# A change to a kernel

A Trainium2 kernel in raw Bass. Each change is traced through the code before it is run; then its result is given, and at the end why.

## The inputs

From the reference program:

~~~python
kernel_name = 'mk_lm_tower_d2_tok_ids256_r4_881ea7'
~~~

The reference program's inputs, by name, type and shape:

~~~text
x: int32 [16, 128]
L0_tok_emb: float32 [64, 128]
L0_tok_W_upd: float32 [128, 128]
L0_tok_b_upd: float32 [128]
L0_tok_W_f: float32 [128, 128]
L0_tok_b_f: float32 [128]
L0_tok_decay_param: float32 [1]
L0_tok_norm_g: float32 [128]
L0_tok_norm_b: float32 [128]
L0_tok_cms_ln_g: float32 [4, 128]
L0_tok_cms_ln_b: float32 [4, 128]
L0_tok_cms_W1: float32 [4, 128, 512]
L0_tok_cms_b1: float32 [4, 512]
L0_tok_cms_W2: float32 [4, 512, 128]
L0_tok_cms_b2: float32 [4, 128]
L0_tok_head_W: float32 [128, 64]
L0_tok_head_b: float32 [64]
L0_attn_slow_W: float32 [1296, 64]
L0_attn_out_W: float32 [64, 256]
L0_attn_ln_g: float32 [64]
L0_attn_ln_b: float32 [64]
L0_ffn_Wr: float32 [64, 8]
L0_ffn_br: float32 [8]
L0_ffn_W1: float32 [8, 64, 128]
L0_ffn_b1: float32 [8, 128]
L0_ffn_W2: float32 [8, 128, 64]
L0_ffn_b2: float32 [8, 64]
L0_ffn_gamma: float32 [64]
L0_ffn_beta: float32 [64]
L1_attn_Wqk: float32 [128, 64]
L1_attn_Wv: float32 [64, 64]
L1_attn_Wpos: float32 [8, 3]
L1_attn_bpos: float32 [8]
L1_attn_Wproj: float32 [64, 64]
L1_attn_bproj: float32 [64]
L1_attn_gating: float32 [8]
L1_ffn_gamma: float32 [64]
L1_ffn_beta: float32 [64]
L1_ffn_Wr: float32 [64, 8]
L1_ffn_br: float32 [8]
L1_ffn_W1: float32 [8, 64, 128]
L1_ffn_b1: float32 [8, 128]
L1_ffn_W2: float32 [8, 128, 64]
L1_ffn_b2: float32 [8, 64]
~~~

## The kernel

This version passes the check below. Parts that the changes do not touch are left out, as marked.

~~~python
from contextlib import ExitStack
import concourse.bass as bass
from concourse import mybir
ALU = mybir.AluOpType
ACT = mybir.ActivationFunctionType
F32 = mybir.dt.float32
I32 = mybir.dt.int32
AX_X = mybir.AxisListType.X
EPS = 1e-5
P = 128
T = 16
DT = 128
NL = 4
VOC = 64
D = 64
NH, DH = 8, 32
HB = NH * DH
E, FF = 8, 128
HD = D // NH
CH = 4
NC = T // CH
NU = NL * NC
N = T * P
GB = 8
NG = P // GB
# ... lines 26 to 28 left out
NS = 4
NW = 7
ROWS = [("norm_g", DT), ("norm_b", DT), ("b2", NL * DT), ("b_upd", DT), ("b_f", DT), ("head_b", VOC), ("decay", 1),
# ... lines 32 to 43 left out
        self.eng, self.sem, self.n = eng, sem, 0
# ... lines 45 to 47 left out
    def settle(self):
        self.eng.wait_ge(self.sem, self.n)
# ... lines 50 to 64 left out
def helds_of(t):
    return [(i, r0, r1) for i, (x, r0, r1) in enumerate(HELDS) if x == t]
def unit(w):
    return divmod(w, NC)
def build(nc, a):
    ROW, NROW = offsets(ROWS)
    COL, NCOL = offsets(COLS)
    with ExitStack() as ctx:
# ... lines 73 to 76 left out
        bank = [ctx.enter_context(nc.psum_tensor(f"bank{i}", [P, 512], F32)) for i in range(8)]
        rows = sb("rows", [P, NROW])
        cols = sb("cols", [P, NCOL])
        ident = sb("ident", [P, P])
        ones = sb("ones", [P, P])
# ... lines 82 to 84 left out
        WA = sb("weights", [P, 2 * NL * 4 * DT])
# ... lines 86 to 88 left out
        w1f = WA[:, 0:NL * 4 * DT]
        w2f = WA[:, NL * 4 * DT:2 * NL * 4 * DT]
# ... lines 91 to 95 left out
        SX = sb("sx", [P, 5 * HB + 2 * NH + 1024 + T * D])
        sloww = SX[:, 0:5 * HB + 2 * NH]
        xa = SX[:, 1296:2320].rearrange("p (k n) -> p k n", k=2)
        outw = sb("outw", [P, 2, D])
        wr = [sb(f"wr_{k}", [P, E]) for k in range(2)]
        def row(name, n=None, parts=P):
            lo, hi = ROW[name]
            return rows[0:parts, lo:hi]
        def col(name, k=0, parts=P):
            lo = COL[name][0]
# ... lines 106 to 108 left out
        XS = sb("xs", [P, T * DT + 1024 + 192])
        X = XS[:, 0:T * DT].rearrange("p (t d) -> p t d", t=T)
        stats = sb("stats", [P, 4, CH, 6])
        mv = sb("mv", [P, 4, CH, 2])
        rstd = sb("rstd", [P, 4, CH])
        xT = XS[:, T * DT:T * DT + 1024].rearrange("p (k n) -> p k n", k=2)
        G = sb("G", [P, 8, 512])
        decay = sb("decay", [P, 4])
# ... lines 117 to 144 left out
        smallv = sb("smallv", [P, 8, 32])
# ... lines 146 to 149 left out
        tok = KKf[:, 0:N].bitcast(I32)
# ... lines 151 to 155 left out
        emb, utab, embf = (RKf[0:VOC, DT * k:DT * k + DT] for k in range(3))
        embT = RKf[:, 3 * DT:3 * DT + VOC]
        wupd, wf = (RKf[:, DT * k:DT * k + DT] for k in (4, 5))
        UVf = UV[:].rearrange("p t n h -> p (t n h)")
        xn_tok = UVf[:, 4096:5120].rearrange("p (k t d) -> p k t d", k=2, t=CH)
# ... lines 161 to 169 left out
        sexp = KKf[:, 0:2048].rearrange("p (k h n) -> p k h n", k=2, h=NH)
# ... lines 171 to 173 left out
        pick = ident[:].rearrange("p (h k) -> p h k", k=32)[:, :, 0:HD + 1]
# ... lines 175 to 179 left out
        smax = RKf[:, 1408:1408 + 2 * NH].rearrange("p (k h) -> p k h", k=2)
# ... lines 181 to 189 left out
        m16 = sb("m16", [P, T])
        m4 = sb("m4", [P, NH // 2])
        lower = sb("lower", [P, E, E])
# ... lines 193 to 213 stand in the diff
        block = ctx.enter_context(nc.Block())
        LN = [("norm", 0), ("norm", 1), ("tok", 0), ("norm", 2), ("tok", 1), ("norm", 3), ("tok", 2), ("tok", 3)]
        LN += [("tok", w) for w in range(NC, NU)]
# ... lines 217 to 220 left out
        LNI = {k: i for i, k in enumerate(LN)}
# ... lines 222 to 241 left out
        def rstd_pool(pool, ch, key, n):
# ... lines 243 to 247 left out
            pool.tensor_tensor(rstd[:, k, 0:n], rstd[:, k, 0:n], neghalf[:, 0:n], ALU.pow).then_inc(s["ln_rstd"], 1)
        def rstd_twice(pool, ch, key, n):
# ... lines 250 to 252 left out
            ch(pool.tensor_scalar(rstd[:, k, 0:n], mv[:, k, 0:n, 1], 1.0 + EPS, EPS * EPS, ALU.mult, ALU.add))
            ch.settle()
            pool.tensor_tensor(rstd[:, k, 0:n], rstd[:, k, 0:n], neghalf[:, 0:n], ALU.pow).then_inc(s["ln_rstd"], 1)
        def norm_stats(dve, ch, key, tiles):
            i = LNI[key]
# ... lines 258 to 261 left out
            for j in range(len(tiles)):
                last = dve.bn_aggr(mv[:, k, j, :], stats[:, k, j, :])
# ... lines 264 to 266 left out
        def norm_apply(dve, key, tiles, outs):
            i = LNI[key]
            k = i % 4
            dve.wait_ge(s["ln_var"], i + 1)
            dve.wait_ge(s["ln_rstd"], i + 1)
            for j, (x, o) in enumerate(zip(tiles, outs)):
                last = dve.tensor_scalar(o, x, mv[:, k, j, 0:1], rstd[:, k, j:j + 1], ALU.subtract, ALU.mult)
            return last
        def relay(eng, g, j):
# ... lines 276 to 295 stand in the diff
            for t, n in ((w1, "w1"), (w2, "w2"), (headw[:], "headw")):
                sp.dma_start(t, a[n]).then_inc(s["load_mlp"], 16)
            sp.dma_start(sloww[0:D], a["sloww"]).then_inc(s["load_attn"], 16)
            sp.dma_start(outw[:], a["outw"]).then_inc(s["load_attn"], 16)
            for k in range(2):
                sp.dma_start(wr[k][0:D], a[f"wr_{k}"]).then_inc(s["load_experts"], 16)
# ... lines 302 to 308 stand in the diff
            for k in range(2):
                for t, n in ((ew1[k][0:D], "ew1"), (ew2[k][:], "ew2"), (eb2[k][:], "eb2")):
                    sp.dma_start(t, a[f"{n}_{k}"]).then_inc(s["load_experts"], 16)
            for t, n in ((wq[:, 0:D], "wq"), (wq[:, D:P], "wq"), (wk[:, 0:D], "wk"), (wk[:, D:P], "wk"),
                         (wv[0:D], "wv"), (wproj[0:D], "wproj")):
                sp.dma_start(t, a[n]).then_inc(s["load_experts"], 16)
            for c in range(NC - 1):
                sp.wait_ge(s["sum_done"], 2 * c + 2)
                sp.dma_start(a["out"][:, CH * c:CH * c + CH, :], H[:, CH * c:CH * c + CH, :]).then_inc(s["stored"], 16)
            sp.wait_ge(s["sum_done"], T // 2 - 1)
            sp.dma_start(a["out"][:, T - CH:T - 2, :], H[:, T - CH:T - 2, :]).then_inc(s["stored"], 16)
            sp.wait_ge(s["out_done"], 1)
            sp.dma_start(a["out"][:, T - 2:, :], H[:, T - 2:, :]).then_inc(s["stored"], 16)
            sp.wait_ge(s["stored"], 16 * (NC + 1))
        @block.gpsimd
        def _(pool):
            ch = Chain(pool, s["pool_chain"])
            ch(pool.memset(ident[:], 0.0))
            ch(pool.memset(ones[:], 1.0))
# ... lines 328 to 345 left out
            pool.wait_ge(s["load_rows"], 48)
# ... lines 347 to 355 left out
            def prepare(w):
# ... lines 357 to 361 left out
                pool.tensor_tensor(xb_tok[:, c], X[:, CH * c:CH * c + CH, :],
                                   b2[:, i, :].unsqueeze(1).broadcast_to([P, CH, DT]), ALU.add).then_inc(s["xb_ready"], 1)
            def row_scale(t):
# ... lines 365 to 368 left out
                pool.tensor_tensor(uv, uv, bsum[:, t].rearrange("p k h -> p (k h)").unsqueeze(2)
                                   .broadcast_to([P, 2 * NH, DH]), ALU.mult).then_inc(s["row_ready"], 1)
            def held(t):
                row_scale(t)
                ch.settle()
                for i, r0, r1_ in helds_of(t):
                    R = r1_ - r0
                    if i >= 4:
                        pool.wait_ge(s["held_mm"], i - 3)
                    pool.wait_ge(s["upd_done"], r1_)
                    out = PH[:, i % 4, 0:2 * HB * R].rearrange("p (r g j) -> p r g j", r=R, j=DH)
                    u = UV[:, r0:r1_].rearrange("p r n (h j) -> p r (n h) j", j=DH)
                    co = C[:, t, 0:2 * NH, r0:r1_].rearrange("p c r -> p r c").unsqueeze(3)\
                        .broadcast_to([P, R, 2 * NH, DH])
                    pool.tensor_tensor(out, u, co, ALU.mult).then_inc(s["held_p"], 1)
            def queries(t):
                part = queries_of(t)
                if part:
                    cq = C[:, t, 2 * NH:KD * NH, 0:t + 1]
                    pool.wait_ge(s["query_row"], t + 1)
                    ch(pool.tensor_tensor(cq, cq, rsum[:, t, 2, :].unsqueeze(2).broadcast_to([P, NH, t + 1]), ALU.mult))
                    ch.settle()
                for i, r0, r1_ in part:
# ... lines 392 to 394 left out
                    pool.wait_ge(s["upd_done"], r1_)
                    out = PQ[:, i % 4, 0:HB * R].rearrange("p (r h j) -> p r h j", r=R, h=NH)
                    u = UV[:, r0:r1_, 0].rearrange("p r (h j) -> p r h j", h=NH)
                    co = C[:, t, 2 * NH:KD * NH, r0:r1_].rearrange("p c r -> p r c").unsqueeze(3)\
                        .broadcast_to([P, R, NH, DH])
                    pool.tensor_tensor(out, u, co, ALU.mult).then_inc(s["query_p"], 1)
            rstd_pool(pool, ch, ("norm", 0), CH)
            affine(0)
# ... lines 403 to 409 stand in the diff
            pool.wait_ge(s["x_mm"], NC)
            for k in range(6):
                last = pool.memset(feat[k][:, :, T, :], 1.0)
# ... lines 413 to 418 left out
                ch(pool.memset(w[D:P], 0.0))
            pool.memset(sloww[D:P], 0.0).then_inc(s["pad"], 1)
            pool.wait_ge(s["pad"], 1)
# ... lines 422 to 427 stand in the diff
            for c in range(NC):
                k = LNI[("a", c)] % 4
                r = slice(CH * c, CH * c + CH)
                full = [P, CH, D]
                once = smallv[:, c, 0:CH]
                ch(pool.tensor_scalar(once, mv[:, k, :, 1], EPS, None, ALU.add))
                ch.settle()
                ch(pool.tensor_tensor(once, once, neghalf[:, 0:CH], ALU.pow))
                ch(pool.tensor_tensor(XN[:, r, :], H[:, r, :], mv[:, k, :, 0].unsqueeze(2).broadcast_to(full), ALU.subtract))
                ch.settle()
                ch(pool.tensor_tensor(XN[:, r, :], XN[:, r, :], once.unsqueeze(2).broadcast_to(full), ALU.mult))
                ch.settle()
                pool.wait_ge(s["a_norm"], c + 1)
                pool.tensor_tensor(H[:, r, :], H[:, r, :], XN[:, r, :], ALU.add).then_inc(s["a_hx"], 1)
            pool.wait_ge(s["a_hx"], NC)
# ... lines 443 to 449 stand in the diff
            pool.wait_ge(s["sums_done"], 1)
            row_scale(0)
            for t in range(1, T):
                if t == CH:
# ... lines 454 to 466 stand in the diff
            for c in range(NC):
                rstd_pool(pool, ch, ("f0", c), CH)
            pool.wait_ge(s["x_norm"], NC)
            for k in range(2):
                pool.tensor_tensor(b2x[:, k], eb2[k][:].unsqueeze(1).broadcast_to([P, T, D]),
                                   m16[:].unsqueeze(2).broadcast_to([P, T, D]), ALU.mult).then_inc(s["b2x_ready"], 1)
# ... lines 473 to 476 left out
            pool.tensor_tensor(rel2, rel, rel, ALU.mult).then_inc(s["p_rel"], 1)
            def weighted(r):
                for t in r:
                    if t >= NW:
                        pool.wait_ge(s["x_down"], t - NW + 1)
                    pool.tensor_tensor(w2w[:, t % NW], ew2[0][:], wts[:, t].unsqueeze(2).broadcast_to([P, E, D]),
                                       ALU.mult).then_inc(s["w2w_ready"], 1)
            def second_norm(c):
                rstd_pool(pool, ch, ("d", c), CH)
                r = slice(CH * c, CH * c + CH)
                pool.wait_ge(s["d_norm"], c + 1)
                pool.tensor_tensor(H[:, r, :], H[:, r, :], row("bproj").unsqueeze(1).broadcast_to([P, CH, D]),
# ... lines 489 to 491 left out
            for c in range(NC):
# ... lines 493 to 497 left out
                ch(pool.tensor_tensor(yb, yb, row("gamma0").unsqueeze(1).broadcast_to([P, CH, D]), ALU.mult))
                ch.settle()
                ch(pool.tensor_tensor(yb, yb, row("beta0").unsqueeze(1).broadcast_to([P, CH, D]), ALU.add))
# ... lines 501 to 513 left out
                    ch.settle()
                h = H[:, 2 * p:2 * p + 2, :]
                pool.tensor_tensor(h, h, y[:, :, 0], ALU.add).then_inc(s["sum_done"], 1)
# ... lines 517 to 523 stand in the diff
                act.wait_ge(s["tok_T"], w + 1)
                if w >= 2:
                    act.wait_ge(s["tok_up"], 4 * (w - 1))
                act.activation(xT[:, w % 2, :], bank[0][:], ACT.Identity, bias=col("ln_b", i),
                               scale=col("ln_g", i)).then_inc(s["tok_hT"], 1)
            def gelus(w):
                i, c = unit(w)
                for f in range(4):
# ... lines 532 to 534 left out
                    act.activation(G[:, 4 * (w % 2) + f, :], up_bank(f)[:], ACT.Gelu,
                                   bias=col("b1", 4 * i + f)).then_inc(s["tok_gelu"], 1)
            def head(c):
# ... lines 538 to 542 left out
                act.activation(xT[:, c % 2, :], bank[0][:], ACT.Copy).then_inc(s["head_xT"], 1)
            def normalised(c):
                act.wait_ge(s["a_T"], c + 1)
                act.activation(oG[0:D, 512 * c:512 * c + 512].rearrange("p (g t b) -> p t g b", g=NG, t=CH),
                               bank[0][0:D, :].rearrange("p (t b g) -> p t g b", t=CH, g=NG), ACT.Identity,
                               bias=col("aln_b", parts=D), scale=col("aln_g", parts=D)).then_inc(s["a_oG"], 1)
                act.activation(oT[0:D, 512 * c:512 * c + 512], bank[0][0:D, :], ACT.Identity, bias=col("aln_b", parts=D),
                               scale=col("aln_g", parts=D)).then_inc(s["a_oT"], 1)
# ... lines 551 to 557 left out
            def save_values(t):
                act.wait_ge(s["uv_mm"], t + 1)
                act.activation(UV[:, t].rearrange("p n h -> p (n h)"), uv_bank(t)[:], ACT.Copy).then_inc(s["uv_saved"], 1)
            def read_keys(t):
                act.wait_ge(s["rk_sub"], t + 1)
                act.activation(RK[:, t, :], kdd[:, t % 2, :], ACT.Exp).then_inc(s["rk_exp"], 1)
            def turned_keys(c, n):
                act.wait_ge(s["rk_T"], 2 * c + n + 1)
                act.activation(feat[4 + n][:, :, CH * c:CH * c + CH, :].rearrange("p g t b -> p t g b"),
                               bank[7][:].rearrange("p (t b g) -> p t g b", t=CH, g=NG), ACT.Copy)                    .then_inc(s["rk_turned"], 1)
            def grams(g):
                for k in range(2):
                    for j in range(2):
                        h = 4 * k + j
                        act.wait_ge(s["gram_mm"], NH * g + h + 1)
                        if g >= NS:
                            relayed(act, g % NS, g // NS)
                        if g == NS - 1:
                            act.wait_ge(s["a_hx"], NC)
                        act.activation(stage[g % NS][:, :, h::NH, :].rearrange("p b k s -> p k b s"),
                                       bank[h][:, 0:KD * GB * SL].rearrange("p (k s b) -> p k b s", k=KD, s=SL),
                                       ACT.Copy).then_inc(s["gram_act"], 1)
            def held_out(t):
                act.wait_ge(s["held_mm"], helds_of(t)[-1][0] + 1)
                if t >= 2:
                    act.wait_ge(s["held_T"], t - 1)
                act.activation(accT[:], held_sum[:], ACT.Copy).then_inc(s["held_saved"], 1)
            def state(t):
                act.wait_ge(s["read_mm"], reads_of("rec", t)[-1][0] + 1)
                if t >= 2:
                    act.wait_ge(s["o_mm"], t - 1)
                act.activation(hsT[:, t % 2, :], h_bank(t)[:, 0:HB], ACT.Copy).then_inc(s["hs_saved"], 1)
            def exponentials(t):
# ... lines 591 to 598 stand in the diff
                if w + 1 < NU:
                    evict_T(w + 1)
            for c in range(1, NC):
# ... lines 602 to 622 left out
            bt = beta[:].rearrange("p t n h -> p (t n h)")
            act.activation(bt, bt, ACT.Exp, scale=-1.0).then_inc(s["beta_exp"], 1)
            for n in range(2):
# ... lines 626 to 631 stand in the diff
                    exponentials(t)
                if t and t + 1 < T:
                    held_out(t + 1)
                state(t)
            def experts(k, c):
# ... lines 637 to 641 left out
                if k == 0:
                    act.activation(dst, src, ACT.Copy).then_inc(s["x_xT"], 1)
                else:
                    act.activation(dst, src, ACT.Identity, bias=col("beta1", parts=D),
                                   scale=col("gamma1", parts=D)).then_inc(s["x_xT"], 1)
            def expert_gelus(k, c, e0=0, e1_=E):
                x = NC * k + c
                for e in range(e0, e1_):
# ... lines 650 to 652 left out
                    act.activation(G2[x % 2][:, e, :], bank[2 + e % 2][:], ACT.Gelu,
                                   bias=col(f"eb1{k}", e)).then_inc(s["x_gelu"], 1)
            act.wait_ge(s["mean_mm"], 1)
            act.activation(meanT[:], bank[7][0:D, 0:T], ACT.Copy, scale=1.0 / P).then_inc(s["mean_ready"], 1)
            experts(0, 0)
            for j in range(3):
                act.wait_ge(s["r_sub"], j + 1)
                act.activation(rsel[0:T, j, :], rsel[0:T, j, :], ACT.Exp).then_inc(s["r_exp"], 1)
# ... lines 661 to 663 left out
            act.activation(wtsT[:], bank[7][:, 256:384], ACT.Copy).then_inc(s["wT_ready"], 1)
            experts(0, 1)
            for c in range(NC):
# ... lines 667 to 670 left out
                if c == 1:
                    act.wait_ge(s["p_sub"], 1)
                    act.activation(plog, plog, ACT.Exp).then_inc(s["p_exp"], 1)
                    act.activation(gate[:, 0, :], row("gating"), ACT.Exp, scale=-1.0).then_inc(s["gate_exp"], 1)
# ... lines 675 to 678 left out
            def take_x(c):
                act.wait_ge(s["d_T"], c + 1)
                if c:
                    act.wait_ge(s["d_v"], c)
                act.activation(xa[0:D, 0, :], bank[0][0:D, :], ACT.Copy).then_inc(s["d_xT"], 1)
            def queries(c, h0, h1):
                act.wait_ge(s["d_q"], c + 1)
                for h in range(h0, h1):
                    act.activation(qd[c % 2][:, h, :], bank[1][:], ACT.Copy,
                                   scale=m4[:, h:h + 1]).then_inc(s["d_qd"], 1)
            def take_keys(c):
                act.wait_ge(s["d_k"], c + 1)
                act.activation(kz[c % 2], bank[0][:], ACT.Copy).then_inc(s["d_kcopy"], 1)
            def take_values(c):
                act.wait_ge(s["d_v"], c + 1)
                act.activation(vaug[c % 2][:, :, :, 0:HD], bank[1][:, 0:CH * D].rearrange("p (t h d) -> p t h d", t=CH, h=NH),
                               ACT.Copy).then_inc(s["d_vcopy"], 1)
            def take_attended(c):
                act.wait_ge(s["at_T"], c + 1)
                act.activation(xa[0:D, 1, :], bank[0][0:D, :], ACT.Copy).then_inc(s["at_xT"], 1)
            def take_positions(c):
                act.wait_ge(s["pos_mm"], c + 1)
                if c:
                    act.wait_ge(s["comb_done"], c)
                act.activation(att2.rearrange("p t (h d) -> p t h d", h=NH),
                               bank[1][:, 0:CH * D].rearrange("p (h t d) -> p t h d", h=NH, t=CH),
                               ACT.Copy).then_inc(s["pos_saved"], 1)
            def save_values_T(p):
                act.wait_ge(s["av_mm"], 2 * p + 2)
                if p >= 2:
                    act.wait_ge(s["av_back"], p - 1)
                act.activation(avT[:, p % 2, :], bank[6][:], ACT.Copy).then_inc(s["av_saved"], 1)
            def take_turned(t):
                for g in range(2):
                    act.wait_ge(s["s_T"], 2 * t + g + 1)
                    if t >= 2:
                        act.wait_ge(s["av_mm"], t - 1)
                    act.activation(pexp[:, t % 2, 4 * g:4 * g + 4, :].rearrange("p h n -> p (h n)"), bank[4 + g][:],
                                   ACT.Copy).then_inc(s["p_ready"], 1)
# ... lines 718 to 722 left out
            for t in range(T):
                c, j = divmod(t, CH)
                if t:
                    take_turned(t - 1)
# ... lines 727 to 737 stand in the diff
                    take_positions(c - 1)
                if j == 3 and c and t < T - 1:
                    take_attended(c - 1)
# ... lines 741 to 750 left out
            def save_weights(h):
                act.wait_ge(s["wT_mm"], 2 + h)
                r = slice(D * h, D * h + D)
                act.activation(wtsT[r, :], bank[6][r, 0:P], ACT.Copy).then_inc(s["wT_ready"], 1)
            def router_exp(h):
                act.wait_ge(s["rl_read"], 1 + h)
                r = rsel[:, 8 * h:8 * h + 8, :]
                act.activation(r, r, ACT.Exp).then_inc(s["rl_exp"], 1)
# ... lines 759 to 773 left out
            expert_gelus(1, 2)
            save_weights(1)
            expert_gelus(1, 3)
# ... lines 777 to 783 stand in the diff
                pe.wait_ge(s["onehot_ready"], c + 1)
                if c >= 2:
                    pe.wait_ge(s["mem_ready"], c - 1)
                mm(bank[4 + c % 2][:], utab[:], onehot[:, 512 * c:512 * c + 512],
                   start=True, stop=True).then_inc(s["u_mm"], 1)
            def embed(c):
                pe.wait_ge(s["mem_ready"], c + 1)
                if c == 0:
                    pe.wait_ge(s["tables_ready"], 2)
                    pe.wait_ge(s["load_emb"], 32)
# ... lines 794 to 797 left out
                for j in range(CH):
                    mm(o[j], onehot[:, t[j]], embf[:], start=(j == 0), stop=False, skip_group_check=True)
                for j in range(CH):
# ... lines 801 to 807 stand in the diff
                    last = nc.tensor.transpose(bank[0][:, P * j:P * j + P], xn_tok[:, w % 2, j, :], ident[:])
                last.then_inc(s["tok_T"], 1)
            def up(w):
# ... lines 811 to 1064 left out
            def bias(k):
# ... lines 1066 to 1070 left out
            pe.wait_ge(s["load_experts"], 16 * 14)
            pe.wait_ge(s["pad"], 2)
# ... lines 1073 to 1077 left out
            mm(bank[7][0:T, 96:96 + E], ones[0:T, 0:T], rout[0:T, 0, :], start=True, stop=True).then_inc(s["load_mm"], 1)
# ... lines 1079 to 1086 left out
            bias(0)
# ... lines 1088 to 1103 left out
            def scores(t):
                n = slice(P * (t % CH), P * (t % CH) + P)
                q_, k_ = qd[t // CH % 2], kz[t // CH % 2]
                if t % CH == 0:
                    pe.wait_ge(s["d_qd"], NH // 2 * (t // CH + 1))
# ... lines 1109 to 1115 stand in the diff
                low.then_inc(s["s_mm0"], 1)
                high.then_inc(s["s_mm1"], 1)
            def turn_scores(t):
                pe.wait_ge(s["s_exp"], t + 1)
                for g in range(2):
                    if t:
                        pe.wait_ge(s["p_ready"], 2 * (t - 1) + g + 1)
                    for j in range(4):
                        last = tr(bank[4 + g][:, P * j:P * j + P], sexp[:, t % 2, 4 * g + j, :], ident[:])
                    last.then_inc(s["s_T"], 1)
            def values(t):
                pe.wait_ge(s["p_ready"], 2 * t + 2)
                j = t % CH
                if j == 0:
                    pe.wait_ge(s["d_vcopy"], t // CH + 1)
                if t and t % 2 == 0:
                    pe.wait_ge(s["av_saved"], t // 2)
# ... lines 1133 to 1136 left out
                last.then_inc(s["av_mm"], 1)
            def values_back(p):
                pe.wait_ge(s["av_saved"], p + 1)
# ... lines 1140 to 1146 left out
                last.then_inc(s["av_back"], 1)
            def turn_input(c):
                pe.wait_ge(s["d_norm"], c + 1)
                if c:
                    pe.wait_ge(s["d_kcopy"], c)
# ... lines 1152 to 1155 left out
                last.then_inc(s["d_T"], 1)
            def project_qk(c):
                pe.wait_ge(s["d_xT"], c + 1)
# ... lines 1159 to 1276 left out
        def _(dve):
            ch = Chain(dve, s["dve_chain"])
            dve.wait_ge(s["consts"], 1)
            def one_hot(c):
# ... lines 1281 to 1283 left out
                dve.tensor_scalar(onehot[:, r], tok[0:VOC, r], iota_f[0:VOC, 0:1], None, ALU.is_equal)\
                    .then_inc(s["onehot_ready"], 1)
            def keeps(c):
                r = slice(512 * c, 512 * c + 512)
                ch(dve.tensor_scalar(keep[:, r], tok[:, r], 0.0, decay[:, 2:3], ALU.is_equal, ALU.max))
                ch.settle()
                ch(dve.memset(keep[:, r].rearrange("p (t q) -> p t q", t=CH)[:, :, 0], 0.0))
# ... lines 1291 to 1297 stand in the diff
            dve.wait_ge(s["decay_exp"], 1)
            ch(dve.tensor_scalar(decay[:, 1:2], decay[:, 0:1], 1.0, None, ALU.add))
            ch.settle()
            ch(dve.reciprocal(decay[:, 2:3], decay[:, 1:2]))
            ch.settle()
            keeps(0)
            dve.wait_ge(s["load_emb"], 32)
            dve.tensor_tensor(embf[:], emb[:], row("b_f", parts=VOC), ALU.add).then_inc(s["tables_ready"], 1)
            def memory(c):
                dve.wait_ge(s["u_mm"], c + 1)
                dve.tensor_tensor_scan(memT[:, 512 * c:512 * c + 512], keep[:, 512 * c:512 * c + 512],
                                       bank[4 + c % 2][:], 0.0, ALU.mult, ALU.add).then_inc(s["mem_ready"], 1)
            def first_tiles(c):
                return [embed_bank(c)[:, DT * j:DT * j + DT] for j in range(CH)]
            def first_stats(c):
                dve.wait_ge(s["x_mm"], c + 1)
                norm_stats(dve, ch, ("norm", c), first_tiles(c))
            def first_apply(c):
                norm_apply(dve, ("norm", c), first_tiles(c), [xtmp[:, CH * c + j, :] for j in range(CH)])\
                    .then_inc(s["norm_scaled"], 1)
            def unit_tiles(w):
                i, c = unit(w)
                return [X[:, CH * c + j, :] for j in range(CH)]
            def unit_stats(w):
                i, c = unit(w)
                if i == 0:
                    dve.wait_ge(s["norm_done"], c + 1)
                else:
                    dve.wait_ge(s["tok_add"], w - NC + 1)
                norm_stats(dve, ch, ("tok", w), unit_tiles(w))
            def unit_norm(w):
                if w >= 2:
                    dve.wait_ge(s["tok_T"], w - 1)
                norm_apply(dve, ("tok", w), unit_tiles(w), [xn_tok[:, w % 2, j, :] for j in range(CH)])\
                    .then_inc(s["tok_norm"], 1)
# ... lines 1333 to 1384 left out
            def sums(t0, t1):
                r = slice(t0, t1)
                ch(dve.reciprocal(rsum[:, r].rearrange("p t k h -> p t (k h)"), C[:, r, :, T]))
                ch.settle()
                ch(dve.tensor_tensor(bsum[:, r], beta[:, r], rsum[:, r, 0:2, :], ALU.mult))
                ch.settle()
                dve.tensor_tensor(bsum2[:, r], bsum[:, r], rsum[:, r, 0:2, :], ALU.mult).then_inc(s["sums_done"], 1)
# ... lines 1392 to 1401 left out
                    dve.tensor_tensor(uv, uv, held_back[:], ALU.subtract).then_inc(s["upd_done"], 1)
                else:
                    dve.tensor_copy(smallv[:, 6, 0:1], rsum[:, 0, 0, 0:1]).then_inc(s["upd_done"], 1)
# ... lines 1405 to 1421 left out
            def read_coefficients(t):
# ... lines 1423 to 1435 left out
                sums = ch.n
# ... lines 1437 to 1453 left out
            def next_query(t):
                update(t)
                dve.wait_ge(s["upd_done"], t + 1)
# ... lines 1457 to 1487 left out
            first_stats(0)
            one_hot(3)
            keeps(3)
# ... lines 1491 to 1504 stand in the diff
                    unit_stats(w + NC)
                    unit_norm(w + NC)
            add(NU - 3)
# ... lines 1508 to 1533 left out
            ch(dve.reciprocal(beta[:], beta[:]))
            for g in range(NG):
                grams(g)
            dve.wait_ge(s["gram_act"], 4 * NG)
# ... lines 1538 to 1545 stand in the diff
            sub, mul, plus = ALU.subtract, ALU.mult, ALU.add
            tt = dve.tensor_tensor
            for k in range(2):
                ch(dve.memset(vaug[k][:, :, :, HD:HD + 1], 1.0))
                ch(dve.memset(vaug[k][:, :, :, HD + 1:], 0.0))
            dve.wait_ge(s["masks"], 2)
            tt(m4[:], m16[:, 0:4], m16[:, 12:16], plus).then_inc(s["m4_ready"], 1)
            dve.wait_ge(s["pad"], 1)
# ... lines 1554 to 1556 left out
            def rank2(x, sel, n, parts):
                shape = [parts, n, E, E]
                own, other = x.unsqueeze(3).broadcast_to(shape), x.unsqueeze(2).broadcast_to(shape)
                a_, b_ = (c[0:parts, 0:n * E * E].rearrange("p (t e f) -> p t e f", t=n, e=E) for c in (cmp1, cmp2))
                ch(tt(a_, other, own, ALU.is_gt))
                ch(tt(b_, other, own, ALU.is_equal))
                ch.settle()
                ch(tt(b_, b_, lower[0:parts].unsqueeze(1).broadcast_to(shape), mul))
                ch.settle()
                ch(tt(a_, a_, b_, plus))
                ch.settle()
                ch(dve.tensor_reduce(sel, a_, AX_X, plus))
# ... lines 1569 to 1571 left out
            def small_softmax(x, j, out):
# ... lines 1573 to 1575 left out
                dve.tensor_scalar(rsel[0:T, j, :], x, m, None, sub).then_inc(s["r_sub"], 1)
# ... lines 1577 to 1660 left out
            tt(plog, plog, comb[:, 0, 0:NH].unsqueeze(2).broadcast_to([P, NH, P]), sub).then_inc(s["p_sub"], 1)
            chunk = [range(CH * c, CH * c + CH) for c in range(NC)]
            def add_experts(c):
                for t in chunk[c]:
                    dve.wait_ge(s["x_down"], t + 1)
                    tt(YB[0][:, t, :], bank[4 + t % 2][:, 0:D], YB[0][:, t, :], plus).then_inc(s["y_read"], 1)
# ... lines 1667 to 1674 left out
            def d_apply(c):
                norm_apply(dve, ("d", c), [H[:, t, :] for t in chunk[c]], [XN[:, t, :] for t in chunk[c]]).then_inc(s["d_norm"], 1)
# ... lines 1677 to 1689 left out
            keep_ = gate[:, 3, :].unsqueeze(1).broadcast_to(th)
            cb = [comb[:, k, :].rearrange("p (t h) -> p t h", t=CH) for k in range(6)]
            ch.settle()
            def normalise(t):
                for g in range(2):
# ... lines 1695 to 1712 stand in the diff
                if c:
                    dve.wait_ge(s["at_T"], c)
                o = bank[7][:, 0:CH * NH * 9].rearrange("p (t h d) -> p t h d", t=CH, h=NH)
                ch(dve.reciprocal(cb[0], o[:, :, :, HD]))
                ch.settle()
                ch(tt(cb[1], cb[0], keep_, mul))
                ch.settle()
                full = [P, CH, NH, HD]
                ch(tt(att.rearrange("p t (h d) -> p t h d", h=NH), o[:, :, :, 0:HD], cb[1].unsqueeze(3).broadcast_to(full), mul))
                ch.settle()
                tt(att, att, att2, plus).then_inc(s["comb_done"], 1)
            def add_attended(c):
# ... lines 1725 to 1727 left out
                tt(hc, bank[0][:, 0:CH * D].rearrange("p (t d) -> p t d", t=CH), hc, plus).then_inc(s["d_add"], 1)
# ... lines 1729 to 1809 left out
def kernel(**inp):
# ... lines 1811 to 1815 left out
    rows = {
# ... lines 1817 to 1862 left out
~~~

## The check

Each version is built for the chip and then run in the instruction-level simulator with its race detector on. The run must end, and the outputs must be finite and agree with the reference within bounds. A version can fail by a data race, a semaphore race, a deadlock, NaN or inf, wrong values, a read of memory that it has not written, or a refusal by the build. The simulator fills memory that was never written with NaN and refuses most reads of bytes that still belong to an earlier tile.

## Change 1, to the kernel above

~~~diff
--- before.py
+++ after.py
@@ -193,21 +193,21 @@
         gate = sb("gate", [P, 4, NH])
         comb = sb("comb", [P, 6, CH * NH])
         s = {n: sem(n) for n in """
-            load_tok_0 load_tok_1 load_tables load_rows load_emb onehot_ready load_mlp load_attn load_experts stored
+            load_tok_0 load_tok_1 unit_first unit_shift load_tables load_update load_rows load_emb onehot_ready load_mlp load_attn load_experts stored
             consts dve_chain act_chain pool_chain
             ln_var ln_rstd decay_exp utab_mm tables_ready u_mm mem_ready x_mm norm_scaled norm_done
             xb_ready tok_norm tok_T tok_hT tok_up tok_gelu tok_down tok_add
             head_T head_xT head_mm head_add
             a_norm a_hx a_T a_oT a_oG pad feat_ones feat_mm feat_exp feat_done uv_mm uv_saved rk_mm rk_sub rk_exp rk_T rk_turned
             beta_exp beta_done
-            gram_mm gram_act gram_dve coef_0 coef_1 coef_2 coef_3 copy_0 copy_1 copy_2 copy_3 sums_done row_ready held_p held_mm upd_done
+            gram_mm gram_act gram_dve coef_0 coef_1 coef_2 coef_3 copy_0 copy_1 copy_2 copy_3 copy_last sums_done row_ready held_p held_mm upd_done
             read_p read_mm h_exp e_sub hs_saved
             held_saved held_T h_T query_row query_p query_mm o_mm o_add
             masks b2x_ready x_norm mean_mm mean_ready logit_mm r_sub r_exp r_prob load_mm r_spread
             spread_mm w_ready wT_mm wT_ready bias_mm base_ready w2w_ready x_T x_xT x_up x_gelu x_down y_read
             f1_norm f_affine m4_ready
             p_rel p_sub p_exp p_done p_T p_evict gate_exp
-            d_norm d_T d_xT d_q d_qd d_k d_kcopy d_v d_vcopy s_mm0 s_mm1 s_sub s_fold s_exp s_T p_ready av_mm av_saved av_back pos_mm pos_saved
+            d_norm d_T d_xT d_q d_qd d_k d_kcopy d_v d_vcopy s_mm0 s_mm1 s_sub s_exp s_T p_ready av_mm av_saved av_back pos_mm pos_saved
             comb_done at_T at_xT proj_mm d_add hb_ready
             e_norm rl_mm rl_read rl_exp sum_done out_done
             """.split()}
@@ -276,20 +276,18 @@
             b = NG * j + g
             eng.dma_start(CF[b:b + 1, 0:T * ROWC].rearrange("p (t x) -> p t x", t=T),
                           stage[g % NS][j:P:GB, j].rearrange("p c s -> p (c s)"))\
-                .then_inc(s[("coef", "copy")[j // (GB // 2)] + f"_{g % NS}"], 16)
+                .then_inc(s["coef_%d" % (g % NS) if j < 3 else "copy_last" if g == NG - 1 and j > 5 else "copy_%d" % (g % NS)], 16)
         def relayed(eng, x, n):
-            for q in ("coef", "copy"):
-                eng.wait_ge(s[f"{q}_{x}"], 16 * (GB // 2) * n)
+            last = x == (NG - 1) % NS and n == NG // NS
+            eng.wait_ge(s[f"coef_{x}"], 16 * 3 * n)
+            eng.wait_ge(s[f"copy_{x}"], 16 * ((GB - 3) * n - (2 if last else 0)))
+            if last:
+                eng.wait_ge(s["copy_last"], 32)
         @block.sync
         def _(sp):
             sp.dma_start(tok[:, 0:512], a["tok"][0:512].partition_broadcast(P)).then_inc(s["load_tok_0"], 16)
-            for t, n in ((embT, "embT"), (wupd, "wupd")):
-                sp.dma_start(t, a[n]).then_inc(s["load_tables"], 16)
             lo, hi = ROW["b_upd"][0], ROW["decay"][1]
-            sp.dma_start(rows[:, lo:hi], a["rows"][lo:hi].partition_broadcast(P)).then_inc(s["load_tables"], 16)
             sp.dma_start(tok[:, 512:], a["tok"][512:].partition_broadcast(P)).then_inc(s["load_tok_1"], 16)
-            for t, n in ((emb, "emb"), (wf, "wf")):
-                sp.dma_start(t, a[n]).then_inc(s["load_emb"], 16)
             sp.dma_start(rows[:, 0:lo], a["rows"][0:lo].partition_broadcast(P)).then_inc(s["load_rows"], 16)
             sp.dma_start(rows[:, hi:], a["rows"][hi:].partition_broadcast(P)).then_inc(s["load_rows"], 16)
             sp.dma_start(cols[:], a["cols"]).then_inc(s["load_rows"], 16)
@@ -302,7 +300,7 @@
             for g in range(NG):
                 sp.wait_ge(s["gram_act"], 4 * g + 4)
                 sp.wait_ge(s["gram_dve"], 4 * g + 4)
-                for j in range(0, GB // 2):
+                for j in range(0, 3):
                     relay(sp, g, j)
             for x in range(NS):
                 relayed(sp, x, len(range(x, NG, NS)))
@@ -403,7 +401,15 @@
             for c in range(NC):
                 if c + 1 < NC:
                     rstd_pool(pool, ch, ("norm", c + 1), CH)
+                if c >= 2:
+                    pool.wait_ge(s["unit_first"], 1)
                 rstd_pool(pool, ch, ("tok", c), CH)
+                k = LNI[("tok", c)] % 4
+                pool.wait_ge(s["ln_rstd"], LNI[("tok", c)] + 1)
+                ch(pool.tensor_tensor(smallv[:, c, 4:4 + CH], mv[:, k, :, 0], rstd[:, k, :], ALU.mult))
+                ch.settle()
+                pool.tensor_scalar(smallv[:, c, 0:CH], smallv[:, c, 4:4 + CH], -1.0, None, ALU.mult)\
+                    .then_inc(s["unit_shift"], 1)
                 if c + 1 < NC:
                     affine(c + 1)
                 prepare(c)
@@ -422,6 +428,8 @@
             ch.settle()
             for w in range(NC, NU):
                 prepare(w)
+                if w < 2 * NC:
+                    pool.wait_ge(s["unit_first"], max(2, w - NC + 1))
                 rstd_pool(pool, ch, ("tok", w), CH)
             for c in range(NC):
                 rstd_twice(pool, ch, ("a", c), CH)
@@ -443,7 +451,7 @@
             for g in range(NG):
                 pool.wait_ge(s["gram_act"], 4 * g + 4)
                 pool.wait_ge(s["gram_dve"], 4 * g + 4)
-                for j in range(GB // 2, GB):
+                for j in range(3, 6 if g == NG - 1 else GB):
                     relay(pool, g, j)
             for x in range(NS):
                 relayed(pool, x, len(range(x, NG, NS)))
@@ -454,13 +462,6 @@
                     pool.wait_ge(s["sums_done"], 2)
                 held(t)
                 queries(t - 1)
-                if t == 1:
-                    pool.wait_ge(s["held_p"], helds_of(1)[-1][0] + 1)
-                    ch(pool.memset(w2f[D:P, 1152:1280], 0.0))
-                    ch(pool.memset(xa[D:P], 0.0))
-                    ch.settle()
-                    pool.memset(w1f[D:P, 0:2048], 0.0).then_inc(s["pad"], 1)
-                    pool.wait_ge(s["pad"], 2)
             queries(T - 1)
             pool.wait_ge(s["load_experts"], 16 * 14)
             pool.wait_ge(s["masks"], 2)
@@ -517,7 +518,13 @@
         @block.scalar
         def _(act):
             ch = Chain(act, s["act_chain"])
-            act.wait_ge(s["load_tables"], 48)
+            for t, n in ((embT, "embT"), (wupd, "wupd")):
+                act.dma_start(t, a[n]).then_inc(s["load_tables"], 16)
+            lo, hi = ROW["b_upd"][0], ROW["decay"][1]
+            act.dma_start(rows[:, lo:hi], a["rows"][lo:hi].partition_broadcast(P)).then_inc(s["load_update"], 16)
+            for t, n in ((emb, "emb"), (wf, "wf")):
+                act.dma_start(t, a[n]).then_inc(s["load_emb"], 16)
+            act.wait_ge(s["load_update"], 16)
             act.activation(decay[:, 0:1], row("decay"), ACT.Exp, scale=-1.0).then_inc(s["decay_exp"], 1)
             def evict_T(w):
                 i, c = unit(w)
@@ -591,8 +598,20 @@
                 act.wait_ge(s["e_sub"], t)
                 act.activation(bankER[:, t % 2, :], dd[:, t % 2, :], ACT.Exp).then_inc(s["h_exp"], 1)
             act.wait_ge(s["load_rows"], 48)
+            def unit_first(c):
+                k = LNI[("tok", c)] % 4
+                act.wait_ge(s["unit_shift"], c + 1)
+                if c >= 2:
+                    act.wait_ge(s["tok_T"], c - 1)
+                for j in range(CH):
+                    last = act.activation(xn_tok[:, c % 2, j, :], X[:, CH * c + j, :], ACT.Identity,
+                                          bias=smallv[:, c, j:j + 1], scale=rstd[:, k, j:j + 1])
+                last.then_inc(s["unit_first"], 1)
+            unit_first(0)
             evict_T(0)
             for w in range(NU):
+                if w + 1 < NC:
+                    unit_first(w + 1)
                 if w == NU - 1:
                     head(0)
                 gelus(w)
@@ -626,6 +645,16 @@
                 turned_keys(NC - 1, n)
             for g in range(NG):
                 grams(g)
+            act.wait_ge(s["gram_act"], 4 * NG)
+            act.wait_ge(s["gram_dve"], 4 * NG)
+            for j in (6, 7):
+                relay(act, NG - 1, j)
+            for x in range(NS):
+                relayed(act, x, len(range(x, NG, NS)))
+            zeros = ones[D:P, 0:1]
+            act.activation(w2f[D:P, 1152:1280], zeros.broadcast_to([D, 128]), ACT.Copy, scale=0.0)
+            act.activation(xa[D:P].rearrange("p k n -> p (k n)"), zeros.broadcast_to([D, 1024]), ACT.Copy, scale=0.0)
+            act.activation(w1f[D:P, 0:2048], zeros.broadcast_to([D, 2048]), ACT.Copy, scale=0.0).then_inc(s["pad"], 1)
             held_out(1)
             for t in range(T):
                 if t:
@@ -727,11 +756,7 @@
                 if t == T - 1:
                     take_attended(NC - 2)
                 act.wait_ge(s["s_sub"], 2 * t + 2)
-                for h in range(4, NH):
-                    last = act.activation(sexp[:, t % 2, h, :], bank[3][:, P * h - 512:P * h - 384], ACT.Exp,
-                                          bias=smax[:, t % 2, h:h + 1], scale=float(HD) ** -0.5)
-                last.then_inc(s["s_fold"], 1)
-                act.activation(sexp[:, t % 2, 0:4], sexp[:, t % 2, 0:4], ACT.Exp, scale=float(HD) ** -0.5).then_inc(s["s_exp"], 1)
+                act.activation(sexp[:, t % 2], sexp[:, t % 2], ACT.Exp, scale=float(HD) ** -0.5).then_inc(s["s_exp"], 1)
                 if t and t % 2 == 0:
                     save_values_T(t // 2 - 1)
                 if j == 0 and c:
@@ -777,7 +802,7 @@
         @block.tensor
         def _(pe):
             mm = nc.tensor.matmul
-            pe.wait_ge(s["load_tables"], 48)
+            pe.wait_ge(s["load_tables"], 32)
             mm(bank[0][0:VOC, 0:DT], embT[:], wupd[:], start=True, stop=True).then_inc(s["utab_mm"], 1)
             pe.wait_ge(s["tables_ready"], 1)
             def embed_update(c):
@@ -801,7 +826,10 @@
                     last = mm(o[j], memT[:, t[j]], wf[:], start=False, stop=True, skip_group_check=True)
                 last.then_inc(s["x_mm"], 1)
             def turn(w):
-                pe.wait_ge(s["tok_norm"], w + 1)
+                if w < NC:
+                    pe.wait_ge(s["unit_first"], w + 1)
+                else:
+                    pe.wait_ge(s["tok_norm"], w - NC + 1)
                 if w:
                     pe.wait_ge(s["tok_hT"], w)
                 for j in range(CH):
@@ -1109,7 +1137,6 @@
                     pe.wait_ge(s["d_kcopy"], t // CH + 1)
                 if t:
                     pe.wait_ge(s["s_sub"], 2 * t)
-                    pe.wait_ge(s["s_fold"], t)
                 for j in range(NH // 2):
                     low = mm(bank[2][:, P * j:P * j + P], q_[0:D, j, n], k_[0:D, n], start=True, stop=True)
                     high = mm(bank[3][:, P * j:P * j + P], q_[D:P, j, n], k_[D:P, n], start=True, stop=True)
@@ -1291,7 +1318,7 @@
                 ch.settle()
             one_hot(0)
             dve.wait_ge(s["utab_mm"], 1)
-            dve.wait_ge(s["load_tables"], 48)
+            dve.wait_ge(s["load_update"], 16)
             ch(dve.tensor_tensor(utab[:], bank[0][0:VOC, 0:DT], row("b_upd", parts=VOC), ALU.add))
             ch.settle()
             dve.memset(utab[0:1, :], 0.0).then_inc(s["tables_ready"], 1)
@@ -1491,14 +1518,17 @@
             first_apply(0)
             memory(3)
             first_stats(1)
+            unit_stats(0)
             first_apply(1)
-            for c in range(NC):
-                unit_stats(c)
-                if c + 2 < NC:
-                    first_stats(c + 2)
-                unit_norm(c)
-                if c + 2 < NC:
-                    first_apply(c + 2)
+            first_stats(2)
+            unit_stats(1)
+            first_apply(2)
+            first_stats(3)
+            dve.wait_ge(s["unit_shift"], 1)
+            unit_stats(2)
+            first_apply(3)
+            unit_stats(3)
+            dve.wait_ge(s["unit_shift"], NC)
             for w in range(NU - NC + 1):
                 add(w)
                 if w + NC < NU:
@@ -1538,8 +1568,8 @@
             dve.wait_ge(s["gram_dve"], 4 * NG)
             ch(dve.memset(bankER[:, 0, :], 1.0))
             row_sums()
+            sums(CH, T)
             next_query(0)
-            sums(CH, T)
             for t in range(T):
                 step(t)
             out_add(T - 1)
@@ -1695,18 +1725,12 @@
                     x = bank[2 + g][:].rearrange("p (h m) -> p h m", h=4)
                     m = smax[:, t % 2, 4 * g:4 * g + 4]
                     dve.wait_ge(s[f"s_mm{g}"], t + 1)
-                    if g:
-                        if t >= 2:
-                            dve.wait_ge(s["s_exp"], t - 1)
-                        ch(dve.tensor_reduce(m, x, AX_X, ALU.max))
-                        ch.settle()
-                        dve.tensor_scalar(m, m, -(float(HD) ** -0.5), None, mul).then_inc(s["s_sub"], 1)
-                        return
                     ch(dve.tensor_reduce(m, x, AX_X, ALU.max))
-                    if t >= 2:
+                    if t >= 2 and g == 0:
                         dve.wait_ge(s["s_T"], 2 * (t - 1))
                     ch.settle()
-                    tt(sexp[:, t % 2, 0:4, :], x, m.unsqueeze(2).broadcast_to([P, 4, P]), sub).then_inc(s["s_sub"], 1)
+                    tt(sexp[:, t % 2, 4 * g:4 * g + 4, :], x, m.unsqueeze(2).broadcast_to([P, 4, P]), sub)\
+                        .then_inc(s["s_sub"], 1)
             def mix(c):
                 dve.wait_ge(s["av_back"], 2 * c + 2)
                 dve.wait_ge(s["pos_saved"], c + 1)
~~~

### Trace

1. Hunks in order.
 - Semaphores: `unit_first`, `unit_shift`, `load_update`, `copy_last` added; `s_fold` dropped.
 - `relay`/`relayed`: new split of the coefficient copies over `coef_x`, `copy_x`, `copy_last`.
 - sync: five loads leave; relays become j = 0..2.
 - gpsimd: `smallv[:, c, 0:8]`, waits on `unit_first`, relays j = 3..7 (3..5 for g = 15), padding memsets removed.
 - scalar: five loads, `unit_first(c)`, relays j = 6, 7 of g = 15, the padding zeros, one Exp over `sexp[:, t % 2]`.
 - tensor: `load_tables` 32, `turn` waits, `s_fold` wait removed.
 - vector: `load_update`, new LN order, `sums(CH, T)` earlier, `normalise` subtracts in both halves.

2. Loads. `load_tables` now gets embT and wupd, 32, and tensor waits 32. The row b_upd..decay signals `load_update`, 16; scalar waits 16 before `row("decay")`, vector waits 16 before `row("b_upd")`. `row("b_f")` lies in the same range and is read later on vector. emb and wf still give `load_emb` 32. Scalar is an HWDGE issuer, which the Trainium skill allows. These counts agree.

3. Relay counts. NG = 16, NS = 4, so g = 15 uses slot 3. Each g sends three to `coef_x`, and each g before 15 five to `copy_x`. For slot 3 after four rounds: 5+5+5+3 = 18, and `16 * (5 * 4 - 2)` = 288 agrees; `copy_last` gets 32 from two DMAs. `last` needs n == 4, so `grams(15)` with n = 3 waits 240, the full three rounds. Can a later round fill an earlier wait? Round n+1 is issued only after `gram_act` 4g+4, and scalar's `grams(g)` runs `relayed` first. The increments of one round are complete before the next starts.

4. Scalar's two relays. They wait `gram_act` 64 and `gram_dve` 64, so stage[3] is complete from both writers. Sync and gpsimd issue the rest without needing scalar's DMAs first, and scalar's later `relayed` needs only theirs and its own. No cycle.

5. Padding. Scalar writes `w2f[D:P, 1152:1280]`, `xa[D:P]`, `w1f[D:P, 0:2048]`, the three old regions, as Copy with scale 0.0 of `ones`, which gpsimd set to 1.0; the result is 0. Does something still use those bytes? The old memsets followed `held(1)`; the new ones follow only `relayed`. Sync writes the lower halves of the w1f and w2f columns after `relayed` alone, so the expert region is free by then on partitions 0..63. Scalar has also passed all grams. xa is columns 1296:2320 of SX, past sloww. Other views of those columns, and of the upper partitions, are left out. Nothing printed conflicts.

6. Does `pad` stay ordered? Gpsimd increments it once, waits for 1, and only then relays; scalar's increment follows `relayed`, which needs those copies. So 1 then 2, in fixed order; tensor's wait for 2 covers both. The increment is on the third activation; the Trainium skill says ScalarE's queue is strict FIFO, and the increment fires at its completion. That sentence does not by itself say earlier ones have landed; the old Exp loop likewise signalled four writes through its last one.

7. LN order. Printed LN: norm0, norm1, tok0, norm2, tok1, norm3, tok2, tok3. Vector now runs `first_stats(0)`, `first_stats(1)`, `unit_stats(0)`, `first_stats(2)`, `unit_stats(1)`, `first_stats(3)`, `unit_stats(2)`, `unit_stats(3)`. They match. Slots: tok0 2, tok1 0, tok2 2, tok3 3, tok4 0, tok5 1, tok6 2, tok7 3.

8. Are mv and rstd slots reused too soon?
 - mv slot 2: tok2 overwrites tok0 after `unit_shift` 1, so gpsimd has read it. Slot 0 for tok4 follows `unit_shift` NC.
 - rstd slot 2 for tok2: gpsimd waits `unit_first` 1. tok4 waits max(2, 1) = 2, covering tok1 in slot 0. tok6 waits 3, covering tok2; tok7 waits 4, covering tok3.
 - norm slots: `first_apply(0)`, `(1)`, `(2)` precede indices 4, 5, 7 on vector.
 All close.

9. Deadlock over this loop. c = 0: gpsimd needs `ln_var` 2 and 3; vector reaches both after `affine(0)` gives `norm_done` 1. Then `affine(1)` needs `first_apply(1)`, which needs `ln_rstd` 2, already given. c = 1: `ln_var` 4 and 5; `unit_stats(1)` needs `norm_done` 2. c = 2: `ln_var` 6, `unit_first` 1 (scalar needs only `unit_shift` 1), `ln_var` 7. `affine(3)` needs `first_apply(3)`. c = 3: `ln_var` 8 from `unit_stats(3)`. Scalar's `unit_first(2)`, at w = 1, needs `tok_T` 1, given by `turn(0)`. No cycle, unless the unseen body of `prepare` waits on `tok_norm`, whose count now starts at w = 4.

10. Values and buffers of `unit_first`. Bias is -mean·rstd and scale rstd, giving (x - mean)·rstd. X is ordered through `norm_done`, vector's stats, `ln_var`, gpsimd and `unit_shift`. Vector's `add(c)` overwrites X only after the transpose and MLP of that chunk. Slot reuse in xn_tok: scalar waits `tok_T` c - 1; vector at w = 4 waits `tok_T` 3, which covers chunk 2. `turn(4)` waits `tok_norm` 1, and `unit_norm(4)` is now the first increment.

11. The wait of `turn(0)` now follows `unit_shift` 1 and does not itself imply `first_apply(1)`; formerly `tok_norm` 1 implied it. Can `turn(0)` or `up(0)` write a bank that `first_apply(1)` still reads? `turn` writes bank[0]; `embed_bank`, `up_bank` and the waits of `up` are left out. Even before the change `first_apply(2)` and `(3)` were unordered with `turn(0)`, so those tiles must have been protected otherwise; whether chunk 1 is cannot be seen. This stays as residual risk.

12. `smallv[:, c, 0:CH]` is rewritten as `once` on gpsimd after it waited `unit_first` 4, so the scalar reads are over.

13. Scores. Tensor's wait `s_sub` 2t now means both subtractions have read banks 2 and 3, because scalar no longer reads bank 3. Vector writes sexp slot t % 2 after `s_T` 2(t - 1), that is after `turn_scores(t - 2)`, which waited `s_exp` t - 1. The g = 1 write follows on the same queue. Scalar's Exp waits `s_sub` 2t + 2 and covers all eight heads; exp(scale·(x - max)) equals the old bias form. t = 0: no `s_T` wait, slot new; t = 15: `s_T` 28. The smax reduce is settled before its use.

14. `sums(CH, T)` earlier reads `C[:, r, :, T]` and beta after `row_sums()`; gpsimd's query scaling touches only columns 0:t+1, at most 0:16, so column 16 is unchanged. `sums_done` order of 1 then 2 is kept provided `row_sums` holds the first call.

15. The printed waits support every moved access. The riskiest new access is scalar's read of rstd while gpsimd recycles its slots, closed by `pool.wait_ge(s["unit_first"], max(2, w - NC + 1))`. The remaining doubt is the earlier `turn(0)` against unseen PSUM bank assignments, and the aliases of xa; a race there would be the likeliest failure. The forecast is a pass.

Verdict before the run: it passes the check (chance of passing: 70 in 100).

### Result

The version passed the check. It also gave the right result on a Trainium2 chip.

## Why change 1 passed

A near version failed with a data race:

~~~text
RaceCondition: Single-core race (core 0)
WRITE(rstd) without proper synchronization with prior op READ(rstd) which is Activation instruction #7, but this WRITE is only synchronized with Activation instructions through #6.
Prior Instruction I-1052 : ACT Activation wait:S[unit_shift]>=1 out=[dt.float32@UV_set+4096:[[8192, 128], [1, 128]]] in=[dt.float32@xs_set:[[3264, 128], [1, 128]], dt.float32@smallv_set:[[256, 128], [1, 1]], dt.float32@rstd_set+8:[[16, 128], [1, 1]], 0] func=ActivationFunctionType.Identity 
[cut]
~~~

From that version to this one:

~~~diff
--- before.py
+++ after.py
@@ -402,4 +402,6 @@
                 if c + 1 < NC:
                     rstd_pool(pool, ch, ("norm", c + 1), CH)
+                if c >= 2:
+                    pool.wait_ge(s["unit_first"], 1)
                 rstd_pool(pool, ch, ("tok", c), CH)
                 k = LNI[("tok", c)] % 4
@@ -427,4 +429,6 @@
             for w in range(NC, NU):
                 prepare(w)
+                if w < 2 * NC:
+                    pool.wait_ge(s["unit_first"], max(2, w - NC + 1))
                 rstd_pool(pool, ch, ("tok", w), CH)
             for c in range(NC):
@@ -1521,8 +1525,9 @@
             first_apply(2)
             first_stats(3)
+            dve.wait_ge(s["unit_shift"], 1)
             unit_stats(2)
             first_apply(3)
             unit_stats(3)
-            dve.wait_ge(s["unit_first"], NC)
+            dve.wait_ge(s["unit_shift"], NC)
             for w in range(NU - NC + 1):
                 add(w)
~~~

The risk is the four-slot ring of `rstd`. `unit_first` makes scalar a reader of `rstd[:, k, j:j + 1]`, while gpsimd writes each slot again four LN entries later.

The near version's message names such a read: `rstd_set+8` is slot 2 (2 × CH = 8), `smallv` is at offset 0, and the wait is `unit_shift>=1`. That is `unit_first(0)` with j = 0. The write is not printed in full. It is likely gpsimd's `rstd_pool(pool, ch, ("tok", c), CH)` at c = 2, since ("tok", 0) and ("tok", 2) have LN indices 2 and 6, both slot 2.

In that version vector's `dve.wait_ge(s["unit_first"], NC)` came after `unit_stats(3)`, too late for this write. Here `pool.wait_ge(s["unit_first"], 1)` precedes it; `unit_first` rises on the last of the four activations. For w = 4 to 7, `max(2, w - NC + 1)` gives 2, 2, 3, 4, which covers the reads in slots 0, 2 and 3.

Of the LN slots that another engine reads, vector overwrites only `mv`, which gpsimd reads, so `unit_shift` 1 and NC suffice for those writes. The deciding rule is the message's: a write must be synchronized with the prior read.

The trace in hindsight. The forecast was right. Step 8 decided it: "rstd slot 2 for tok2: gpsimd waits `unit_first` 1" is the near version's likely pair. Step 15 names the later wait for w = 4 to 7 as the closing line, while the message points at the c = 2 wait.

Step 13 has a false word: "slot new". `sexp` views `KKf[:, 0:2048]`, and `tok` views `KKf[:, 0:N]`, so those bytes had an earlier use. The earlier order there is not all printed. Step 1's "new LN order" holds only for where the applies stand: the order of the statistics is the one before the change.

The other counts hold: 288, 32, 240, 28 and the slots.

Steps 5, 9, 11 and 14 rested on left-out lines: the aliases of `xa`, `prepare`, the banks, `row_sums`. The pass settles these for the simulator; on the chip one right result was seen.

To carry over. When a per-entry value in a reused slot gains a reader on another engine, list the slot's next writer and find the wait on that engine that covers the last read, here `unit_first` on gpsimd before `rstd_pool`.
